# A change to a kernel

A Trainium2 kernel in raw Bass. Each change is traced through the code before it is run; then its result is given, and at the end why.

## The inputs

From the reference program:

~~~python
kernel_name = 'mk_decoder_postln_d1_seqx_r8_62f7e4'
~~~

The reference program's inputs, by name, type and shape:

~~~text
x: float32 [32, 128, 128]
ctx_1024: float32 [32, 128, 128]
mask_BxS2_ik1: int32 [32, 128]
L0_attn_ln1_g: float32 [128]
L0_attn_ln1_b: float32 [128]
L0_attn_ln2_g: float32 [128]
L0_attn_ln2_b: float32 [128]
L0_attn_ln3_g: float32 [128]
L0_attn_ln3_b: float32 [128]
L0_attn_w_pot: float32 [128, 2]
L0_attn_b_pot: float32 [2]
L0_attn_w_bk: float32 [2, 128]
L0_attn_b_bk: float32 [128]
L0_attn_w_qkv: float32 [128, 1536]
L0_attn_b_qkv: float32 [1536]
L0_attn_w_out: float32 [512, 128]
L0_attn_b_out: float32 [128]
L0_attn_w_ff1: float32 [128, 512]
L0_attn_b_ff1: float32 [512]
L0_attn_w_ff2: float32 [512, 128]
L0_attn_b_ff2: float32 [128]
L0_xattn_Wq: float32 [128, 128]
L0_xattn_bq: float32 [128]
L0_xattn_Wk: float32 [128, 128]
L0_xattn_bk: float32 [128]
L0_xattn_Wv: float32 [128, 128]
L0_xattn_bv: float32 [128]
L0_xattn_Wo: float32 [128, 128]
L0_xattn_bo: float32 [128]
L0_ffn_Wr: float32 [8, 128]
L0_ffn_W1: float32 [8, 512, 128]
L0_ffn_b1: float32 [8, 512]
L0_ffn_W2: float32 [8, 128, 512]
L0_ffn_b2: float32 [8, 128]
~~~

## The kernel

This version passes the check below. Parts that the changes do not touch are left out, as marked.

~~~python
from contextlib import ExitStack
import numpy as np
import concourse.bass as bass
from concourse import mybir
F32 = mybir.dt.float32
BF16 = mybir.dt.bfloat16
U32 = mybir.dt.uint32
F32R = mybir.dt.float32r
I32 = mybir.dt.int32
ALU = mybir.AluOpType
ACT = mybir.ActivationFunctionType
AX = mybir.AxisListType
P = 128
SEQS = 32
T = 4
G = SEQS // T
GT = T * P
HEADS, HD = 8, 64
PAIRS = HEADS // 2
XH, XD = 16, 8
XC = XH // 4
FF = 512
FC = FF // P
# ... lines 24 to 26 left out
UNROLL = 4
REGION = (SEQS + TILES - SEQS * TOPK + 1) * P
ETA, DT, GAMMA_FLOOR, EPS = 0.1, 0.01, 0.1, 1e-5
XSCALE = XD ** -0.5
MASKED = -100.0
CL = 8
CN = P // CL
# ... lines 34 to 40 stand in the diff
        if t + 1 < T:
            jobs += [f"mx{t + 1}i{i}" for i in range(4)] + [f"k{t + 1}"]
        jobs += [f"st{t}i{i}" for i in range(4)]
        if t + 1 < T:
            jobs += [f"mT{t + 1}"]
# ... lines 46 to 57 stand in the diff
NTH = {name: sum(BANK[m] == BANK[name] for m in JOBS[:n]) for n, name in enumerate(JOBS)}
PER_GROUP = [sum(1 for b in BANK.values() if b == n) for n in range(NB)]
NTH_FIRST = {name: sum(BANK[m] == BANK[name] for m in AHEAD[:n]) for n, name in enumerate(AHEAD)}
FIRST = [sum(BANK[m] == n for m in AHEAD) for n in range(NB)]
def bass_decoder(nc, A):
    ctx = ExitStack()
    with ctx:
        def sb(name, shape, dt=F32):
            return ctx.enter_context(nc.sbuf_tensor(name, shape, dt))
        def sem(name):
            return ctx.enter_context(nc.semaphore(name))
        bank = [ctx.enter_context(nc.psum_tensor(f"bank{n}", [P, 512], F32)) for n in range(NB)]
# ... lines 70 to 73 left out
        after = sb("after", [P, P])
# ... lines 75 to 84 stand in the diff
        w_pot, b_pot = sb("w_pot", [P, 2]), sb("b_pot", [1, 2])
# ... lines 86 to 98 left out
        w_ff1 = sb("w_ff1", [P, FF])
# ... lines 100 to 109 stand in the diff
        wr_t = sb("wr_t", [P, EXP])
# ... lines 111 to 119 left out
        zeros = sb("zeros", [P, P])
# ... lines 121 to 136 left out
        negmax = [sb(f"negmax{n}", [P, 4, 32]) for n in range(2)]
# ... lines 138 to 143 stand in the diff
        zpot_row = sb("zpot_row", [2, SEQS * P])
# ... lines 145 to 183 left out
        xnT = sb("xnT", [P, GT])
# ... lines 185 to 190 left out
        decay = sb("decay", [P, T, P])
# ... lines 192 to 194 left out
        at = [mix[:, 1, n * GT * 2:(n + 1) * GT * 2].rearrange("p (r a n) -> p r a n", r=2, a=PAIRS)
              for n in range(2)]
        hebT = [sb(f"hebT{n}", [P, PAIRS, P]) for n in range(2)]
        hT = sb("hT", [P, FC, GT])
# ... lines 199 to 206 stand in the diff
        rsum = sb("rsum", [P, T, XH])
        cx = sb("cx", [P, T, XH, XD])
        cxT = sb("cxT", [P, GT])
# ... lines 210 to 238 left out
        part = [xf, xab]
        out_tiles = [x2, xb]
        full = [sem(f"bank{n}_full") for n in range(NB)]
        free = [sem(f"bank{n}_drained") for n in range(NB)]
# ... lines 243 to 247 left out
        ctx_loaded = sem("ctx_loaded")
        zseq_loaded = sem("zseq_loaded")
        mask_loaded, maskb_ready = sem("mask_loaded"), sem("maskb_ready")
        pool_const = sem("pool_const")
# ... lines 252 to 262 left out
        folded = sem("folded")
# ... lines 264 to 271 left out
        rstd_ready = sem("rstd_ready")
# ... lines 273 to 280 stand in the diff
        places_ready = sem("places_ready")
# ... lines 282 to 312 left out
        def take(pe, g, name):
            b = BANK[name]
            pe.wait_ge(free[b], nth(g, name) + 1)
            return bank[b]
        def filled(eng, g, name):
            b = BANK[name]
            eng.wait_ge(full[b], nth(g, name) + 1)
            return bank[b]
        def drained(eng, g, name):
            eng.wait_ge(free[BANK[name]], nth(g, name) + 2)
        def pad(eng, experts):
            for e in experts:
                n_pad = 1 if e < EXP - 1 else TILES - SEQS * TOPK + 1
                end = eng.value_load(ends_i[0:1, e:e + 1], min_val=e * REGION, max_val=e * REGION + SEQS * P)
                eng.dma_start(xs[bass.ds(end, n_pad * P), :].rearrange("(a p) n -> p a n", p=P),
                              zeros[:, :].unsqueeze(1).broadcast_to([P, n_pad, P])).then_inc(padded, 16)
# ... lines 329 to 336 left out
        LOADS = [
# ... lines 338 to 342 left out
            (w_bk_bc[:, 1, :], A["w_bk"][1:2, :].broadcast_to([P, P])),
            (b_bk_bc[:, :], A["b_bk"].broadcast_to([P, P])),
            (w_qkv[:, :], A["w_qkv"]), (b_qk[:, :], A["b_qk"]), (b_v_row[:, :], A["b_v"]),
# ... lines 346 to 355 stand in the diff
            (home_all[:, :, :], A["home"]), (home_now[:, :, :], A["home"][:, 0:T, :]),
            (slot_u[:, :, :], A["no_slot"]),
            (slot_base[:, :], A["slot_base"].broadcast_to([P, EXP])),
# ... lines 359 to 364 left out
        def _(sp):
            for dst, src in PRE_LOADS:
                sp.dma_start(dst, src).then_inc(pre_loaded, 16)
            for q in range(4):
                part = slice(q * 2 * GT, (q + 1) * 2 * GT)
                sp.dma_start(xT_all[:, part], A["xT"][:, part]).then_inc(xT_loaded[q], 16)
            for q in range(4):
                sp.dma_start(x_all[:, 8 * q:8 * q + 8, :],
                             A["x"][:, 8 * q:8 * q + 8, :]).then_inc(x_loaded[q], 16)
            for dst, src in LOADS:
# ... lines 375 to 394 stand in the diff
                return sp.value_load(tab[0:1, 1, bass.ds(j, 1)], min_val=0, max_val=EXP * REGION - P)
# ... lines 396 to 398 left out
            rows = [row_of(n) for n in range(UNROLL)]
            sp.wait_ge(padded, 16 * EXP)
            sp.wait_ge(scattered, 16 * SEQS * TOPK)
            def row_in(j, n, row):
                sp.wait_ge(turned, j + 1)
                sp.sem_inc(sp_held, 1)
                sp.dma_start(xt[n % UNROLL], xs[bass.ds(row, P), :]).then_inc(x_in[n % UNROLL], 16)
            def home_of(n, row, pace):
# ... lines 407 to 409 left out
                sp.dma_start(home[:, n:n + 1], homes[bass.ds(row, P), :]).then_inc(home_in[n], 16)
# ... lines 411 to 448 left out
        def _(act):
# ... lines 450 to 459 left out
            for dst, src in EXPERT_LOADS:
                act.dma_start(dst, src).then_inc(experts_loaded, 16)
# ... lines 462 to 466 left out
            nc.scalar.activation(zabs[:, :], zln[:, :], ACT.Ln, bias=1.0).then_inc(zln_ready, 1)
            act.wait_ge(bias_ready, 4)
            act.wait_ge(folded, 12)
            def drain(g, name, dst, func=ACT.Copy, bias=None, scale=1.0, src=None):
# ... lines 471 to 473 left out
                nc.scalar.activation(dst, src_ap, func, scale=scale, **kw).then_inc(free[BANK[name]], 1)
            def turned_and_decay(g):
                drain(g, "xh2T", xqT[:, :])
# ... lines 477 to 520 stand in the diff
                        drain(g, f"st{t}i{i}", pT[t % 2][:, i, :, :].rearrange("p c n -> p (c n)"), ACT.Exp)
# ... lines 522 to 524 left out
                drain(g, "cxT", cxT[:, :])
# ... lines 526 to 533 stand in the diff
            def gelu(j, n):
                act.wait_ge(h_mm, j + 1 + 2)
                act.wait_ge(y_mm, j + 1)
                for c in range(FC):
                    ins = nc.scalar.activation(hx[n][:, c, :], bank[2 + n][:, c * P:(c + 1) * P], ACT.Gelu,
                                               bias=w1c[n][:, FF + c:FF + c + 1])
# ... lines 540 to 572 left out
        def _(pool):
            nc.gpsimd.memset(ones[:, :], 1.0).then_inc(pool_const, 1)
            nc.gpsimd.memset(mean_w[:, :], 1.0 / P).then_inc(pool_const, 1)
            nc.gpsimd.memset(minus_half[:, :], -0.5).then_inc(pool_const, 1)
            nc.gpsimd.memset(Y[:, 0:2, :, :, :], 0.0).then_inc(pool_const, 1)
            nc.gpsimd.memset(S[:, 0, :], 0.0).then_inc(pool_const, 1)
            nc.gpsimd.memset(vpad[:, :, :, :], 0.0).then_inc(pool_const, 1)
            nc.gpsimd.memset(zeros[:, :], 0.0).then_inc(pool_const, 1)
            nc.gpsimd.memset(ones_b[:, :], 1.0).then_inc(pool_const, 1)
            for n in range(2):
                nc.gpsimd.memset(negmax[n][:, :, :], 0.0).then_inc(pool_const, 1)
            pool.wait_ge(pool_const, 10)
            nc.gpsimd.memset(Y[:, 0, 0, 0, :], 1.0).then_inc(pool_const, 1)
            nc.gpsimd.memset(Y[:, 1, 1, 0, :], 1.0).then_inc(pool_const, 1)
            nc.gpsimd.memset(S[:, 0, 2:3], 1.0).then_inc(pool_const, 1)
            nc.gpsimd.memset(vpad[:, :, :, XD:XD + 1], 1.0).then_inc(pool_const, 1)
# ... lines 589 to 595 left out
                                    ).then_inc(cols_ready, 1)
# ... lines 597 to 603 stand in the diff
            nc.gpsimd.tensor_copy(tri_b[:, :], tri[:, :]).then_inc(folded, 1)
            nc.gpsimd.tensor_copy(counts[:, :], slot_base[:, :]).then_inc(folded, 1)
            nc.gpsimd.memset(x_all[:, SEQS:, :], 0.0).then_inc(folded, 1)
            pool.wait_ge(bias_mm, 3)
            pool.sem_inc(pool_held, 1)
            nc.gpsimd.tensor_scalar(w_qkv[:, :], w_qkv[:, :], ln2_g[:, 0:1], None, ALU.mult).then_inc(folded, 1)
            nc.gpsimd.tensor_scalar(w_ff1[:, :], w_ff1[:, :], ln3_g[:, 0:1], None, ALU.mult).then_inc(folded, 1)
# ... lines 611 to 623 left out
            def first_sums(k):
                nc.gpsimd.tensor_tensor(
                    xbk[:, :, :], x_all[:, bass.ds(k * T, T), :],
                    b_bk_bc[:, :].unsqueeze(1).broadcast_to([P, T, P]), ALU.add).then_inc(xbk_ready, 1)
                nc.gpsimd.tensor_tensor(
                    cumg[:, :, :], gamma[:, bass.ds(k * T, T)].unsqueeze(2).broadcast_to([P, T, P]),
                    tri[:, :].unsqueeze(1).broadcast_to([P, T, P]), ALU.mult).then_inc(cumg_ready, 1)
# ... lines 631 to 733 left out
        def _(dve):
            nc.vector.memset(gamma[:, SEQS:], 0.0).then_inc(scan_link, 1)
            nc.vector.memset(green[:, :, SEQS:], 0.0).then_inc(scan_link, 1)
            dve.wait_ge(pre_loaded, 16 * len(PRE_LOADS))
            dve.wait_ge(pool_const, 14)
            nc.vector.tensor_scalar(w_potg[:, :], w_pot[:, :], ln1_g[:, 0:1], None, ALU.mult
                                    ).then_inc(wpotg_ready, 1)
            nc.vector.tensor_scalar(lnb_cols[:, 0, :], ones[:, :], ln1_b[:, 0:1], None, ALU.mult
                                    ).then_inc(lnb_ready, 1)
            dve.wait_ge(wmean_mm, 1)
            nc.vector.tensor_tensor(w_potc[:, :], w_potg[:, :], bank[2][:, 0:2], ALU.subtract
# ... lines 745 to 752 left out
            for n in range(SEQS):
                last = nc.vector.bn_aggr(mv1[:, n, :], st1[:, n, :])
            last.then_inc(mv1_ready, 1)
# ... lines 756 to 758 left out
            nc.vector.tensor_tensor(
                zpot[:, :, :], bank[4][:, 0:2 * SEQS].rearrange("p (a s) -> p a s", a=2),
                rstd1[:, :].unsqueeze(1).broadcast_to([P, 2, SEQS]), ALU.mult).then_inc(zlink, 1)
# ... lines 762 to 785 left out
            rows = 2 * SEQS
# ... lines 787 to 833 left out
            def v3(buf):
# ... lines 835 to 855 left out
            link(nc.vector.tensor_tensor(green[:, 0, 0:SEQS], den[:, 0, :], gb[:, :], ALU.mult))
# ... lines 857 to 865 stand in the diff
            dve.wait_ge(bias_mm, 2)
# ... lines 867 to 871 left out
            def ln_stats(g, stage, t, src):
                dve.wait_ge(sum_ready, ln_nth(g, stage, t) + 1)
                nc.vector.bn_stats(stats[:, t, :], src).then_inc(bn_ready, 1)
# ... lines 875 to 902 left out
            def keys(g, p):
                b = filled(dve, g, f"k{p}")
                nc.vector.tensor_scalar(kT[:, p, :], b[:, :], bg_qk[:, PAIRS + p:PAIRS + p + 1], None,
                                        ALU.add).then_inc(free[BANK[f"k{p}"]], 1)
            def values(g, t):
                b = filled(dve, g, f"v{t}")
                nc.vector.tensor_tensor(v_sb[:, t, :], b[:, :], bg_v[:, :], ALU.add
                                        ).then_inc(free[BANK[f"v{t}"]], 1)
            def decayed(g, t):
                if t == 0:
                    drained(dve, g, "decay")
                for r in range(2):
                    b = filled(dve, g, f"at{t}r{r}")
                    nc.vector.tensor_tensor(
# ... lines 917 to 931 stand in the diff
                keys(None, p)
            for t in range(T):
# ... lines 934 to 941 stand in the diff
                        dve.wait_ge(x1b_ready, g + 1)
                    b = filled(dve, g, f"wo{t}")
                    nc.vector.tensor_tensor(x2[:, t, :], b[:, 0:P], x1b[:, t, :], ALU.add
                                            ).then_inc(free[BANK[f"wo{t}"]], 1)
                    drained(dve, g, f"wo{t}")
                    dve.sem_inc(sum_ready, 1)
# ... lines 948 to 959 stand in the diff
                ln_apply(g, LN3, 2, x2[:, 2, :], xn[:, 2, :])
                ln_apply(g, LN3, 3, x2[:, 3, :], xn[:, 3, :])
                first_sums(g, g + 1)
                def residual(name, dst, other):
                    b = filled(dve, g, name)
                    nc.vector.tensor_tensor(dst, b[:, 0:P], other, ALU.add).then_inc(free[BANK[name]], 1)
                def residual_stats(stage, name, t, src):
                    drained(dve, g, name)
# ... lines 968 to 976 left out
                def maxima(t):
                    for i in range(4):
                        b = filled(dve, g, f"mx{t}i{i}")
                        nc.vector.tensor_reduce(
                            negmax[t % 2][:, i, 28:28 + XC], b[:, :].rearrange("p (c n) -> p c n", c=XC),
                            AX.X, ALU.max, negate=True).then_inc(free[BANK[f"mx{t}i{i}"]], 1)
# ... lines 983 to 985 left out
                    nc.vector.tensor_tensor(
                        qm[t % 2][:, :, :], b[:, 0:P].unsqueeze(1).broadcast_to([P, XC, P]),
                        qr[:, :, t * P:(t + 1) * P].bitcast(F32), ALU.add).then_inc(free[BANK[f"mT{t}"]], 1)
                def normalise(t):
                    b = filled(dve, g, f"ctT{t}")
                    heads = b[:, :].rearrange("p (h n) -> p h n", n=32)
                    nc.vector.reciprocal(rsum[:, t, :], heads[:, :, XD]).then_inc(rsum_ready, 1)
                    dve.wait_ge(rsum_ready, g * T + t + 1)
                    nc.vector.tensor_tensor(
# ... lines 995 to 1003 stand in the diff
                        maxima(t + 1)
# ... lines 1005 to 1022 left out
                nc.vector.tensor_copy(lg[:, :, :].rearrange("p t e -> p (t e)"), b[:, 0:T * EXP]
                                      ).then_inc(free[BANK["rl"]], 1)
                drained(dve, g, "rl")
# ... lines 1026 to 1050 left out
                dve.wait_ge(route_link, g * 6 + 5)
                nc.vector.reciprocal(gate_all[:, bass.ds(g * T, T), 0], wsum[:, :])
# ... lines 1053 to 1059 stand in the diff
                    counts[:, :].unsqueeze(1).broadcast_to([P, T, EXP]), ALU.add).then_inc(places_ready, 1)
                dve.wait_ge(places_ready, g * 3 + 1)
                nc.vector.tensor_tensor(counts[:, :], counts[:, :], b[:, T * EXP:T * EXP + EXP], ALU.add
                                        ).then_inc(free[BANK["rank"]], 1)
                for k in range(TOPK):
                    ins = nc.vector.tensor_tensor(picked[:, :, k, :], onehot[:, :, k, :], places[:, :, :],
# ... lines 1066 to 1069 left out
                                        ).then_inc(places_ready, 1)
# ... lines 1071 to 1077 stand in the diff
                ins.then_inc(table_link, 1)
                dve.wait_ge(table_link, tl[0])
            drained(dve, G - 1, "rank")
# ... lines 1081 to 1166 left out
        @block.tensor
        def _(pe):
            mm = nc.tensor.matmul
            pe.wait_ge(pre_loaded, 16 * len(PRE_LOADS))
            pe.wait_ge(pool_const, 14)
            pe.wait_ge(wpotg_ready, 1)
            mm(bank[2][:, 0:2], mean_w[:, :], w_potg[:, :], start=True, stop=True).then_inc(wmean_mm, 1)
            pe.wait_ge(lnb_ready, 1)
            mm(bank[3][:, 0:2], lnb_cols[:, 0, :], w_pot[:, :], start=True, stop=False)
            mm(bank[3][:, 0:2], ones[0:1, :], b_pot[:, :], start=False, stop=True).then_inc(potbias_mm, 1)
# ... lines 1177 to 1188 left out
            for part in range(2):
                for way, perm in enumerate((ident, antid)):
                    last = mm(bank[5][SEQS * way:SEQS * way + SEQS, P * part:P * part + P],
                              diag[:, part, :], perm[:, :], start=True, stop=True)
            last.then_inc(drow_mm, 1)
            pe.wait_ge(weights_loaded, 16 * len(LOADS))
            for j in range(2 * PAIRS):
                last = mm(bank[7][:, j:j + 1], w_qkv[:, j * P:(j + 1) * P], ln2_b[:, :], start=True, stop=True)
            last.then_inc(bias_mm, 1)
            pe.wait_ge(cols_ready, 2)
            mm(bank[2][:, :], lnb_cols[:, 1, :], w_qkv[:, 2 * FF:3 * FF], start=True, stop=False)
            mm(bank[2][:, :], ones[0:1, :], b_v_row[:, :], start=False, stop=True).then_inc(bias_mm, 1)
            for j in range(FC):
                last = mm(bank[3][:, j:j + 1], w_ff1[:, j * P:(j + 1) * P], ln3_b[:, :], start=True, stop=True)
# ... lines 1203 to 1206 left out
            for part in range(2):
                o = bank[6][:, SEQS * part:SEQS * part + SEQS]
                mm(o, frac[0:2 * SEQS, part, :], fold_id[:, :], start=True, stop=False)
                last = mm(o, d_row[0:SEQS, part, :], neg_id[:, :], start=False, stop=True)
# ... lines 1211 to 1215 left out
            def done(ins, name):
                ins.then_inc(full[BANK[name]], 1)
# ... lines 1218 to 1226 left out
            def wide(g, name, lhsT, rhs):
                b = take(pe, g, name)
                done(mm(b[:, :], lhsT, rhs, start=True, stop=True), name)
# ... lines 1230 to 1238 left out
            def queries(g, p):
                if p == 0:
                    drained(pe, g, "xh2T")
# ... lines 1242 to 1246 left out
            def all_drained(g, names):
                order = NTH_FIRST if g is None else NTH
                for name in names:
                    if not any(BANK[m] == BANK[name] and order[m] > order[name] for m in names):
                        drained(pe, g, name)
            def scores(g, t, r):
# ... lines 1253 to 1255 left out
                rows = slice(HD * r, HD * r + HD)
                for p in range(PAIRS):
# ... lines 1258 to 1270 stand in the diff
            for p in range(PAIRS):
# ... lines 1272 to 1274 left out
                values(None, t)
# ... lines 1276 to 1283 stand in the diff
                    b = take(pe, g, f"hpv{t}")
                    for r in range(2):
                        if t >= 2:
                            drained(pe, g, f"at{t}r{r}")
# ... lines 1288 to 1292 left out
                def heb_out(t):
                    drained(pe, g, f"hpv{t}")
# ... lines 1295 to 1298 left out
                    done(ins, f"wo{t}")
# ... lines 1300 to 1313 stand in the diff
                b = take(pe, g, "cv")
# ... lines 1315 to 1318 left out
                drained(pe, g, "xh3T")
                for c in range(FC):
                    wide(g, f"ff1c{c}", w_ff1[:, tile(c)], xnT[:, :])
                for t in range(T):
                    b = take(pe, g, f"ff2t{t}")
                    for c in range(FC):
                        if t == 0:
                            drained(pe, g, f"ff1c{c}")
                        ins = mm(b[:, 0:P], hT[:, c, tile(t)], w_ff2[:, c, :], start=(c == 0),
                                 stop=(c == FC - 1))
                    done(ins, f"ff2t{t}")
# ... lines 1330 to 1343 stand in the diff
                        for c in range(XC):
                            ins = mm(b[:, tile(c)], qr[rows, c, tile(t)], kr[rows, c, tile(t)],
                                     start=True, stop=True)
                        done(ins, f"mx{t}i{i}")
                def turn_max(t):
                    for i in range(4):
                        drained(pe, g, f"mx{t}i{i}")
# ... lines 1351 to 1353 left out
                def key_scores(t):
                    drained(pe, g, f"mT{t}")
                    for i in range(4):
                        b = take(pe, g, f"st{t}i{i}")
                        rows = slice(32 * i, 32 * i + 32)
# ... lines 1359 to 1362 left out
                def attend(t):
                    b = take(pe, g, f"xpv{t}")
                    for i in range(4):
                        drained(pe, g, f"st{t}i{i}")
# ... lines 1367 to 1391 left out
                for t in range(T):
                    drained(pe, g, f"ctT{t}")
# ... lines 1394 to 1397 left out
                drained(pe, g, "cxT")
                for t in range(T):
                    b = take(pe, g, f"xo{t}")
                    done(mm(b[:, 0:P], cxT[:, tile(t)], wo_t[:, :], start=True, stop=True), f"xo{t}")
# ... lines 1402 to 1408 stand in the diff
                b = take(pe, g, "rl")
# ... lines 1410 to 1422 left out
                for t in range(T):
# ... lines 1424 to 1430 stand in the diff
            pe.wait_ge(table_ready, 1)
# ... lines 1432 to 1472 left out
def host_layout(inp):
# ... lines 1474 to 1495 stand in the diff
        "ctxT": c(f["ctx_1024"].reshape(SEQS * P, P).T), "mask": c(f["mask_BxS2_ik1"].reshape(1, -1)),
        "w_pot": f["L0_attn_w_pot"], "b_pot": f["L0_attn_b_pot"].reshape(1, 2),
        "ln1_g": f["L0_attn_ln1_g"].reshape(P, 1), "ln1_b": f["L0_attn_ln1_b"].reshape(P, 1),
        "ln2_g": f["L0_attn_ln2_g"].reshape(P, 1), "ln2_b": f["L0_attn_ln2_b"].reshape(P, 1),
        "ln3_g": f["L0_attn_ln3_g"].reshape(P, 1), "ln3_b": f["L0_attn_ln3_b"].reshape(P, 1),
        "ident": np.eye(P, dtype=np.float32), "antid": c(np.eye(P, dtype=np.float32)[::-1]),
# ... lines 1502 to 1508 stand in the diff
        "b_v": c(b[2 * FF:].reshape(1, FF)),
        "w_out": c(f["L0_attn_w_out"].reshape(PAIRS, P, P).transpose(1, 0, 2)),
        "b_out": f["L0_attn_b_out"].reshape(1, P),
# ... lines 1512 to 1522 stand in the diff
        "w1_t": c(np.concatenate([f["L0_ffn_W1"].transpose(2, 0, 1),
                                  f["L0_ffn_b1"].reshape(EXP, FC, P).transpose(2, 0, 1)], axis=2)),
# ... lines 1525 to 1533 left out
def kernel(**inputs):
# ... lines 1535 to 1538 left out
    A = {k[3:]: nc.dram_tensor(k, v.shape, mybir.dt.from_np(v.dtype), kind="ExternalInput").ap()
         for k, v in arrays.items()}
    A["out"] = nc.dram_tensor("out", (P, SEQS, P), F32, kind="ExternalOutput").ap()
# ... lines 1542 to 1544 left out
~~~

## The check

Each version is built for the chip and then run in the instruction-level simulator with its race detector on. The run must end, and the outputs must be finite and agree with the reference within bounds. A version can fail by a data race, a semaphore race, a deadlock, NaN or inf, wrong values, a read of memory that it has not written, or a refusal by the build. The simulator fills memory that was never written with NaN and refuses most reads of bytes that still belong to an earlier tile. The race detector takes semaphore waits and drains, with what follows from them, as order. Queue order serves between TensorE's matmuls and transposes, except in the row-tile case below; on another engine it does not order a compute instruction's write after an earlier compute instruction's read, whatever the distance. It also counts as data races, when nothing orders them, two engines on one PSUM bank and 32-partition quadrant, reads included; two matmuls from different row tiles of one tiling mode into one bank and quadrant; and two Pool instructions in which different Q7 cores both read or both write the same 16 partitions, the cores being counted from each operand's start partition. A wait on an engine's compute instruction covers its earlier compute instructions. Most reads of SBUF or PSUM bytes last written under another tensor's name are refused, padding included.

## Change 1, to the kernel above

~~~diff
--- before.py
+++ after.py
@@ -34,7 +34,7 @@
 FAR = 1.0e5
 AHEAD = (["xh2T", "decay"] + [f"{n}{p}" for p in range(PAIRS) for n in ("q", "k")]
          + [f"v{t}" for t in range(T)] + [f"at{t}r{r}" for t in range(2) for r in range(2)]
-         + ["kp0", "kp1"])
+         + ["kf"])
 def attention_jobs():
     jobs = [f"mx0i{i}" for i in range(4)] + ["q1", "mT0"]
     for t in range(T):
@@ -46,12 +46,12 @@
         jobs += [f"xpv{t}", ("q2", "q3", "v0", "v1")[t], f"ctT{t}"]
     return jobs
 JOBS = (
-    ["hpv0", "at2r0", "at2r1", "kp2", "hpv1", "wo0", "at3r0", "at3r1", "hpv2", "wo1",
-     "kp3", "hpv3", "wo2", "wo3", "cv", "xh3T"]
+    ["hpv0", "at2r0", "at2r1"] + [f"ks{c}" for c in range(XC)] + ["hpv1", "wo0", "at3r0", "at3r1", "hpv2",
+     "wo1", "hpv3", "wo2", "wo3", "cv", "xh3T"]
     + [f"ff1c{c}" for c in range(FC)] + [f"ff2t{t}" for t in range(T)]
-    + ["xh2T", "decay", "xaT"] + [f"qp{c}" for c in range(XC)] + ["q0", "k0"]
+    + ["xh2T", "decay", "xaT", "qf", "q0", "k0"] + [f"qs{c}" for c in range(XC)]
     + attention_jobs() + ["cxT", "v2"] + [f"xo{t}" for t in range(T)]
-    + ["v3", "at0r0", "at0r1", "kp0", "xbT", "at1r0", "rl", "at1r1", "rank", "kp1"]
+    + ["v3", "at0r0", "at0r1", "kf", "xbT", "at1r0", "rl", "at1r1", "rank"]
 )
 NB = 8
 BANK = {name: n % NB for n, name in enumerate(JOBS)}
@@ -75,10 +75,10 @@
         ident_b = sb("ident_b", [P, P], BF16)
         future_b = sb("future_b", [P, P], BF16)
         ones = sb("ones", [P, P])
-        pos_only = sb("pos_only", [1, P])
-        pos_only_b = sb("pos_only_b", [1, P], BF16)
-        mask_i = sb("mask_i", [1, GT], I32)
-        mask_b = sb("mask_b", [1, GT], BF16)
+        pos_only = sb("pos_only", [P, P])
+        pos_only_b = sb("pos_only_b", [P, P], BF16)
+        mask_i = sb("mask_i", [P, GT], I32)
+        mask_b = sb("mask_b", [P, GT], BF16)
         ln1_g, ln1_b = sb("ln1_g", [P, 1]), sb("ln1_b", [P, 1])
         ln2_g, ln2_b = sb("ln2_g", [P, 1]), sb("ln2_b", [P, 1])
         ln3_g, ln3_b = sb("ln3_g", [P, 1]), sb("ln3_b", [P, 1])
@@ -100,10 +100,10 @@
         b_ff1, bg_ff1 = sb("b_ff1", [P, FC]), sb("bg_ff1", [P, FC])
         w_ff2 = sb("w_ff2", [P, FC, P])
         b_ff2_bc = sb("b_ff2_bc", [P, P])
-        wq_pad, wk_pad = sb("wq_pad", [P, XC, P]), sb("wk_pad", [P, XC, P])
-        bq_pad, bk_pad = sb("bq_pad", [P, XC]), sb("bk_pad", [P, XC])
+        wq_t, wk_t = sb("wq_t", [P, P]), sb("wk_t", [P, P])
+        bq_col, bk_col = sb("bq_col", [P, 1]), sb("bk_col", [P, 1])
         q_ones, k_ones = sb("q_ones", [P, XC]), sb("k_ones", [P, XC])
-        low_rows = sb("low_rows", [P, 2])
+        place_r = sb("place_r", [P, 4, P], F32R)
         wv_t, wo_t = sb("wv_t", [P, P]), sb("wo_t", [P, P])
         bv_col, bo_row = sb("bv_col", [P, 1]), sb("bo_row", [1, P])
         bo_bc = sb("bo_bc", [P, P])
@@ -138,6 +138,7 @@
         group_ctx, ctx = ctx, ctx.enter_context(ExitStack())
         xT_all = sb("xT_all", [P, SEQS * P])
         future = sb("future", [P, P])
+        place = sb("place", [P, 4, P])
         st1 = sb("st1", [P, SEQS, 6])
         mv1 = sb("mv1", [P, SEQS, 2])
         rstd1 = sb("rstd1", [P, SEQS])
@@ -199,8 +200,7 @@
         ctxT = sb("ctxT", [P, GT])
         xa = sb("xa", [P, T, P])
         xab = sb("xab", [P, T, P])
-        qp = kp = hT
-        high = [sb(f"high{n}", [P, GT], F32R) for n in range(2)]
+        high, low = sb("high", [P, GT], F32R), sb("low", [P, GT], F32R)
         qr, kr = sb("qr", [P, XC, GT], F32R), sb("kr", [P, XC, GT], F32R)
         qm = [sb(f"qm{n}", [P, XC, P], F32R) for n in range(2)]
         cT = [sb(f"cT{n}", [P, XC, P]) for n in range(2)]
@@ -273,8 +273,7 @@
         xn_ready = sem("xn_ready")
         x1b_ready, xf_ready, xsum_ready, xab_ready = (
             sem("x1b_ready"), sem("xf_ready"), sem("xsum_ready"), sem("xab_ready"))
-        qhigh_ready, khigh_ready = sem("qhigh_ready"), sem("khigh_ready")
-        qr_ready, kr_ready = sem("qr_ready"), sem("kr_ready")
+        high_ready, low_ready = sem("high_ready"), sem("low_ready")
         negmax_ready = sem("negmax_ready")
         rsum_ready = sem("rsum_ready")
         below_ready, ratio_ready, route_link = sem("below_ready"), sem("ratio_ready"), sem("route_link")
@@ -346,10 +345,10 @@
             (w_out[:, :, :], A["w_out"]), (b_out_bc[:, :], A["b_out"].broadcast_to([P, P])),
             (w_ff1[:, :], A["w_ff1"]), (b_ff1[:, :], A["b_ff1"]), (w_ff2[:, :, :], A["w_ff2"]),
             (b_ff2_bc[:, :], A["b_ff2"].broadcast_to([P, P])),
-            (wq_pad[:, :, :], A["wq_pad"]), (wk_pad[:, :, :], A["wk_pad"]),
-            (bq_pad[:, :], A["bq_pad"]), (bk_pad[:, :], A["bk_pad"]),
+            (wq_t[:, :], A["wq_t"]), (wk_t[:, :], A["wk_t"]),
+            (bq_col[:, :], A["bq"]), (bk_col[:, :], A["bk"]),
             (q_ones[:, :], A["q_ones"]), (k_ones[:, :], A["k_ones"]),
-            (low_rows[:, :], A["low_rows"]),
+            (place[:, :, :], A["place"]),
             (wv_t[:, :], A["wv_t"]), (wo_t[:, :], A["wo_t"]), (bv_col[:, :], A["bv"]),
             (bo_row[:, :], A["bo"]), (wr_t[:, :], A["wr_t"]),
             (iota_e[:, :], A["iota_e"].broadcast_to([P, EXP])), (iota_t[:, :], A["iota_t"]),
@@ -375,20 +374,23 @@
                 sp.dma_start(dst, src).then_inc(weights_loaded, 16)
             sp.dma_start(homes[0:EXP * REGION, :].rearrange("(p n) a -> p (n a)", p=P), A["spare"].rearrange("(p n) a -> p (n a)", p=P)
                          ).then_inc(spare_filled, 16)
+            def load_mask(at):
+                sp.dma_start(mask_i[0:P:32, :], A["mask"][:, bass.ds(at, GT)].broadcast_to([4, GT])
+                             ).then_inc(mask_loaded, 16)
             sp.wait_ge(green_ready, 1)
             sp.dma_start(ctxT[:, :], A["ctxT"][:, 0:GT]).then_inc(ctx_loaded, 16)
-            sp.dma_start(mask_i[:, :], A["mask"][:, 0:GT]).then_inc(mask_loaded, 16)
+            load_mask(0)
             with sp.Fori(0, G - 1) as g:
                 filled(sp, g, "cv")
                 sp.dma_start(ctxT[:, :], A["ctxT"][:, bass.ds(g * GT + GT, GT)]).then_inc(ctx_loaded, 16)
-                sp.dma_start(mask_i[:, :], A["mask"][:, bass.ds(g * GT + GT, GT)]).then_inc(mask_loaded, 16)
+                load_mask(g * GT + GT)
                 sp.wait_ge(home_scattered, g * (16 * T * TOPK) + 16 * T * TOPK)
                 sp.sem_inc(home_free, 1)
                 sp.wait_ge(scattered, g * (16 * T * TOPK) + 16 * T * TOPK)
                 sp.sem_inc(xb_free, 1)
             filled(sp, G - 1, "cv")
             sp.dma_start(ctxT[:, :], A["ctxT"][:, 0:GT]).then_inc(ctx_loaded, 16)
-            sp.dma_start(mask_i[:, :], A["mask"][:, 0:GT]).then_inc(mask_loaded, 16)
+            load_mask(0)
             sp.wait_ge(home_scattered, 16 * SEQS * TOPK)
             sp.sem_inc(home_free, 1)
             def row_of(j):
@@ -477,44 +479,44 @@
                 drain(g, "decay", decay[:, :, :].rearrange("p t n -> p (t n)"), ACT.Exp, scale=-DT)
             def queries(g, p):
                 drain(g, f"q{p}", qT[:, p, :], ACT.Identity, bias=bg_qk[:, p:p + 1])
-            def split(g, k, name, c, full, bias, high_ready, before):
+            def high_part(g, k, name, bias, use, last):
                 b = filled(act, g, name)
-                if before is not None:
-                    act.wait_ge(*before)
-                nc.scalar.activation(high[c % 2][:, :], b[:, :], ACT.Identity, bias=bias
-                                     ).then_inc(high_ready, 1)
-                nc.scalar.activation(full, b[:, :], ACT.Identity, bias=bias
-                                     ).then_inc(free[BANK[name]], 1)
-            def split_keys(g, k, c):
-                if c >= 2:
-                    before = (kr_ready, k * XC + c - 1)
-                else:
-                    before = None if g is None else (qr_ready, g * XC + c + 3)
-                split(g, k, f"kp{c}", c, kp[:, c, :], bk_pad[:, c:c + 1], khigh_ready, before)
-            def split_queries(g, c):
-                before = (qr_ready, g * XC + c - 1) if c >= 2 else (kr_ready, g * XC + c + 3)
-                split(g, g, f"qp{c}", c, qp[:, c, :], bq_pad[:, c:c + 1], qhigh_ready, before)
+                if last is not None:
+                    drained(act, *last)
+                nc.scalar.activation(high[:, :], b[:, :], ACT.Identity, bias=bias).then_inc(high_ready, 1)
+            def keys_high(g, k):
+                high_part(g, k, "kf", bk_col[:, 0:1], 2 * k, None if g is None else (g, f"qs{XC - 1}"))
+            def queries_high(g):
+                high_part(g, g, "qf", bq_col[:, 0:1], 2 * g + 1, (g, f"ks{XC - 1}"))
+            def placed_keys(g, c):
+                b = filled(act, g, f"ks{c}")
+                nc.scalar.activation(kr[:, c, :], b[:, :], ACT.Identity, bias=k_ones[:, c:c + 1]
+                                     ).then_inc(free[BANK[f"ks{c}"]], 1)
+            def placed_queries(g, c):
+                b = filled(act, g, f"qs{c}")
+                nc.scalar.activation(qr[:, c, :], b[:, :], ACT.Identity, bias=q_ones[:, c:c + 1]
+                                     ).then_inc(free[BANK[f"qs{c}"]], 1)
             turned_and_decay(None)
             for p in range(PAIRS):
                 queries(None, p)
-            split_keys(None, 0, 0)
-            split_keys(None, 0, 1)
+            keys_high(None, 0)
             with act.Fori(0, G) as g:
                 for t in range(T):
                     drain(g, f"hpv{t}", hebT[t % 2][:, :, :].rearrange("p a n -> p (a n)"))
-                    if t in (0, 2):
-                        split_keys(g, g, 2 + t // 2)
+                    if t == 0:
+                        for c in range(XC):
+                            placed_keys(g, c)
                 drain(g, "cv", vpad[:, :, :, 0:XD].rearrange("p t h d -> p (t h) d"),
                       src=lambda b: b[:, :].rearrange("p (n d) -> p n d", d=XD))
                 drain(g, "xh3T", xnT[:, :])
-                act.wait_ge(kr_ready, g * XC + XC)
                 for c in range(FC):
                     drain(g, f"ff1c{c}", hT[:, c, :], ACT.Gelu_apprx_tanh, bias=bg_ff1[:, c:c + 1])
                 turned_and_decay(g)
                 drain(g, "xaT", xnT[:, :])
-                for c in range(XC):
-                    split_queries(g, c)
+                queries_high(g)
                 queries(g, 0)
+                for c in range(0, XC, 2):
+                    placed_queries(g, c)
                 queries(g, 1)
                 for t in range(T):
                     for i in range(4):
@@ -526,8 +528,7 @@
                 drain(g, "xbT", xnT[:, :])
                 act.wait_ge(below_ready, g + 1)
                 nc.scalar.activation(ratio[:, :], below[:, :], ACT.Exp).then_inc(ratio_ready, 1)
-                split_keys(g, g + 1, 0)
-                split_keys(g, g + 1, 1)
+                keys_high(g, g + 1)
             act.wait_ge(ends_ready, 1)
             pad(act, range(1, EXP, 2))
             act.sem_inc(gelu_done, 2)
@@ -597,7 +598,8 @@
             nc.gpsimd.tensor_scalar(lnb_cols[:, 2, :], ones[:, :], bv_col[:, 0:1], None, ALU.mult
                                     ).then_inc(cols_ready, 1)
             nc.gpsimd.tensor_scalar(w_out[:, :, :], w_out[:, :, :], ETA, None, ALU.mult).then_inc(folded, 1)
-            nc.gpsimd.tensor_scalar(wq_pad[:, :, :], wq_pad[:, :, :], XSCALE, None, ALU.mult).then_inc(folded, 1)
+            nc.gpsimd.tensor_scalar(wq_t[:, :], wq_t[:, :], XSCALE, None, ALU.mult).then_inc(folded, 1)
+            nc.gpsimd.tensor_copy(place_r[:, :, :], place[:, :, :]).then_inc(folded, 1)
             nc.gpsimd.tensor_copy(ident_b[:, :], ident[:, :]).then_inc(folded, 1)
             nc.gpsimd.tensor_copy(future_b[:, :], future[:, :]).then_inc(folded, 1)
             nc.gpsimd.tensor_copy(pos_only_b[:, :], pos_only[:, :]).then_inc(folded, 1)
@@ -857,9 +859,7 @@
             nc.vector.scalar_tensor_tensor(out=green[:, 1, 0:SEQS], in0=den[:, 1, :], scalar=-1.0,
                                            in1=gb[:, :], op0=ALU.mult, op1=ALU.mult).then_inc(green_ready, 1)
             dve.wait_ge(weights_loaded, 16 * len(LOADS))
-            nc.vector.scalar_tensor_tensor(out=bq_pad[:, :], in0=bq_pad[:, :], scalar=XSCALE, in1=q_ones[:, :],
-                                           op0=ALU.mult, op1=ALU.add).then_inc(folded, 1)
-            nc.vector.tensor_tensor(bk_pad[:, :], bk_pad[:, :], k_ones[:, :], ALU.add).then_inc(folded, 1)
+            nc.vector.tensor_scalar(bq_col[:, :], bq_col[:, :], XSCALE, None, ALU.mult).then_inc(folded, 1)
             dve.wait_ge(bias_mm, 1)
             nc.vector.tensor_tensor(bg_qk[:, :], bank[7][:, 0:2 * PAIRS], b_qk[:, :], ALU.add
                                     ).then_inc(bias_ready, 1)
@@ -917,15 +917,20 @@
                         at[t % 2][:, r, :, :], b[:, :].rearrange("p (a n) -> p a n", a=PAIRS),
                         decay[:, t, :].unsqueeze(1).broadcast_to([P, PAIRS, P]), ALU.mult
                     ).then_inc(free[BANK[f"at{t}r{r}"]], 1)
-            def split(g, k, name, which, c, full, out, high_ready, split_ready):
-                dve.wait_ge(high_ready, k * XC + c + 1)
-                drained(dve, g, name)
+            def low_part(g, name, bias, use):
+                b = filled(dve, g, name)
+                dve.wait_ge(high_ready, use + 1)
                 nc.vector.scalar_tensor_tensor(
-                    out=out, in0=high[c % 2][:, :].bitcast(F32),
-                    scalar=low_rows[:, which:which + 1], in1=full, op0=ALU.mult, op1=ALU.add
-                ).then_inc(split_ready, 1)
-            def split_keys(g, k, c):
-                split(g, k, f"kp{c}", 1, c, kp[:, c, :], kr[:, c, :], khigh_ready, kr_ready)
+                    out=low[:, :], in0=b[:, :], scalar=bias, in1=high[:, :].bitcast(F32),
+                    op0=ALU.add, op1=ALU.subtract).then_inc(free[BANK[name]], 1)
+            def keys_low(g, k):
+                low_part(g, "kf", bk_col[:, 0:1], 2 * k)
+            def queries_low(g):
+                low_part(g, "qf", bq_col[:, 0:1], 2 * g + 1)
+            def placed_queries(g, c):
+                b = filled(dve, g, f"qs{c}")
+                nc.vector.tensor_scalar(qr[:, c, :], b[:, :], q_ones[:, c:c + 1], None, ALU.add
+                                        ).then_inc(free[BANK[f"qs{c}"]], 1)
             dve.sem_inc(xb_free, 1)
             first_sums(None, 0)
             for p in range(PAIRS):
@@ -934,8 +939,7 @@
                 values(None, t)
             decayed(None, 0)
             decayed(None, 1)
-            split_keys(None, 0, 0)
-            split_keys(None, 0, 1)
+            keys_low(None, 0)
             with dve.Fori(0, G) as g:
                 def heb_sum(t):
                     if t == 0:
@@ -948,12 +952,10 @@
                     ln_stats(g, LN3, t, x2[:, t, :])
                     ln_moments(g, LN3, t)
                 decayed(g, 2)
-                split_keys(g, g, 2)
                 heb_sum(0)
                 decayed(g, 3)
                 heb_sum(1)
                 ln_apply(g, LN3, 0, x2[:, 0, :], xn[:, 0, :])
-                split_keys(g, g, 3)
                 heb_sum(2)
                 ln_apply(g, LN3, 1, x2[:, 1, :], xn[:, 1, :])
                 heb_sum(3)
@@ -995,9 +997,10 @@
                         cx[:, t, :, :], heads[:, :, 0:XD],
                         rsum[:, t, :].unsqueeze(2).broadcast_to([P, XH, XD]), ALU.mult
                     ).then_inc(free[BANK[f"ctT{t}"]], 1)
-                for c in range(XC):
-                    split(g, g, f"qp{c}", 0, c, qp[:, c, :], qr[:, c, :], qhigh_ready, qr_ready)
+                queries_low(g)
                 keys(g, 0)
+                for c in range(1, XC, 2):
+                    placed_queries(g, c)
                 maxima(0)
                 for t in range(T):
                     if t + 1 < T:
@@ -1053,7 +1056,7 @@
                 nc.vector.reciprocal(wrec[:, :], wsum[:, :]).then_inc(route_link, 1)
                 dve.wait_ge(route_link, g * 6 + 6)
                 nc.vector.tensor_tensor(gate_all[:, bass.ds(g * T, T), 1], ratio[:, :], wrec[:, :], ALU.mult)
-                split_keys(g, g + 1, 0)
+                keys_low(g, g + 1)
                 b = filled(dve, g, "rank")
                 nc.vector.tensor_tensor(
                     places[:, :, :], b[:, 0:T * EXP].rearrange("p (t e) -> p t e", t=T),
@@ -1071,7 +1074,6 @@
                 dve.wait_ge(places_ready, g * 3 + 3)
                 dve.wait_ge(home_free, g + 1)
                 nc.vector.tensor_copy(slot_u[:, :, :], slot_f[:, :, :]).then_inc(slot_ready, 1)
-                split_keys(g, g + 1, 1)
             tl = [0]
             def tlink(ins):
                 tl[0] += 1
@@ -1258,13 +1260,29 @@
                     ins = mm(b[:, tile(p)], kT[rows, p, tile(t)], qT[rows, p, tile(t)],
                              start=True, stop=True)
                 done(ins, f"at{t}r{r}")
-            def context_keys(g, k, c):
-                if c == 0:
-                    pe.wait_ge(ctx_loaded, k * 16 + 16)
-                    pe.wait_ge(maskb_ready, k + 1)
-                b = take(pe, g, f"kp{c}")
-                mm(b[:, :], wk_pad[:, c, :], ctxT[:, :], start=True, stop=False)
-                done(mm(b[:, :], pos_only_b[:, :], mask_b[:, :], start=False, stop=True), f"kp{c}")
+            def context_keys(g, k):
+                pe.wait_ge(ctx_loaded, k * 16 + 16)
+                wide(g, "kf", wk_t[:, :], ctxT[:, :])
+            def place_keys(g):
+                drained(pe, g, "kf")
+                pe.wait_ge(maskb_ready, g + 1)
+                b = [take(pe, g, f"ks{c}") for c in range(XC)]
+                for part, rows in enumerate((high, low)):
+                    for c in range(XC):
+                        r = slice(32 * c, 32 * c + 32)
+                        mm(b[c][:, :], place_r[r, 2 + part, :], rows[r, :], start=(part == 0), stop=False)
+                for c in range(XC):
+                    r = slice(32 * c, 32 * c + 1)
+                    done(mm(b[c][:, :], pos_only_b[r, :], mask_b[r, :], start=False, stop=True), f"ks{c}")
+            def place_queries(g):
+                drained(pe, g, "qf")
+                b = [take(pe, g, f"qs{c}") for c in range(XC)]
+                for part, rows in enumerate((high, low)):
+                    for c in range(XC):
+                        r = slice(32 * c, 32 * c + 32)
+                        ins = mm(b[c][:, :], place_r[r, part, :], rows[r, :], start=(part == 0), stop=(part == 1))
+                        if part == 1:
+                            done(ins, f"qs{c}")
             def ahead_drained(g):
                 all_drained(g, [f"v{t}" for t in range(T)] + [f"at{t}r{r}" for t in range(2) for r in range(2)])
             turn_and_decay(None, 0)
@@ -1276,8 +1294,7 @@
             for t in range(2):
                 for r in range(2):
                     scores(None, t, r)
-            context_keys(None, 0, 0)
-            context_keys(None, 0, 1)
+            context_keys(None, 0)
             ahead_drained(None)
             with pe.Fori(0, G) as g:
                 def weigh(t):
@@ -1300,14 +1317,13 @@
                 weigh(0)
                 scores(g, 2, 0)
                 scores(g, 2, 1)
-                context_keys(g, g, 2)
+                place_keys(g)
                 weigh(1)
                 heb_out(0)
                 scores(g, 3, 0)
                 scores(g, 3, 1)
                 weigh(2)
                 heb_out(1)
-                context_keys(g, g, 3)
                 weigh(3)
                 heb_out(2)
                 heb_out(3)
@@ -1330,14 +1346,16 @@
                 turn_and_decay(g, g + 1)
                 turn(g, "xaT", LNA, xa)
                 drained(pe, g, "xaT")
-                for c in range(XC):
-                    wide(g, f"qp{c}", wq_pad[:, c, :], xnT[:, :])
+                wide(g, "qf", wq_t[:, :], xnT[:, :])
                 queries(g, 0)
                 keys(g, 0)
+                place_queries(g)
                 def max_scores(t):
                     if t == 0:
-                        pe.wait_ge(qr_ready, g * XC + XC)
-                        pe.wait_ge(kr_ready, g * XC + XC)
+                        for c in range(XC):
+                            drained(pe, g, f"ks{c}")
+                        for c in range(XC):
+                            drained(pe, g, f"qs{c}")
                     for i in range(4):
                         b = take(pe, g, f"mx{t}i{i}")
                         rows = slice(32 * i, 32 * i + 32)
@@ -1402,7 +1420,7 @@
                 values(g, 3)
                 scores(g, 0, 0)
                 scores(g, 0, 1)
-                context_keys(g, g + 1, 0)
+                context_keys(g, g + 1)
                 turn(g, "xbT", LNB, xb)
                 scores(g, 1, 0)
                 drained(pe, g, "xbT")
@@ -1424,7 +1442,6 @@
                     ins = mm(b[:, T * EXP:T * EXP + EXP], ones_b[:, :], chosen[:, t, :], start=(t == 0),
                              stop=(t == T - 1))
                 done(ins, "rank")
-                context_keys(g, g + 1, 1)
                 ahead_drained(g)
             for b in range(NB):
                 pe.wait_ge(free[b], G * PER_GROUP[b] + FIRST[b] + 1)
@@ -1474,22 +1491,18 @@
     f = {k: np.asarray(v) for k, v in inp.items()}
     i128 = np.arange(P)
     c = np.ascontiguousarray
-    def quadrants(w):
-        src = w.reshape(XC, 4, XD, -1)
-        dst = np.zeros((XC, 4, 32, src.shape[-1]), w.dtype)
-        for n in range(3):
-            dst[:, :, n * XD:(n + 1) * XD] = src
-        return c(dst.reshape(XC, P, -1).transpose(2, 0, 1))
+    head, d = np.divmod(np.arange(32), XD)
+    place = np.zeros((XC, 32, 4, 4, 32), np.float32)
+    for which, copies in enumerate(((0, 1), (2,), (0, 2), (1,))):
+        for n in copies:
+            place[:, np.arange(32), which, head, n * XD + d] = 1.0
     row_one = np.zeros((4, 32, XC), np.float32)
     row_one[:, 24, :] = 1.0
     k_one = np.zeros((4, 32, XC), np.float32)
     for n in range(XC):
         k_one[:, 28 + n, n] = 1.0
-    pos = np.zeros((1, 4, 32), np.float32)
+    pos = np.zeros((P, 4, 32), np.float32)
     pos[:, :, 24] = MASKED
-    low = np.zeros((4, 32, 2), np.float32)
-    low[:, 16:24, 0] = -1.0
-    low[:, 8:16, 1] = -1.0
     b = f["L0_attn_b_qkv"]
     return {
         "x": c(f["x"].transpose(1, 0, 2)), "xT": c(f["x"].reshape(SEQS * P, P).T),
@@ -1502,7 +1515,7 @@
         "tri": (i128[:, None] <= i128[None, :]).astype(np.float32),
         "after": (i128[:, None] > i128[None, :]).astype(np.float32),
         "future": (i128[None, :] < i128[:, None]).astype(np.float32) * np.float32(FAR),
-        "pos_only": pos.reshape(1, P),
+        "pos_only": pos.reshape(P, P), "place": place.reshape(P, 4, P),
         "fold_id": c(np.tile(np.eye(SEQS, dtype=np.float32), (2, 1))),
         "w_bk": f["L0_attn_w_bk"], "b_bk": f["L0_attn_b_bk"].reshape(1, P),
         "w_qkv": f["L0_attn_w_qkv"], "b_qk": c(b[:2 * FF].reshape(2 * PAIRS, P).T),
@@ -1512,11 +1525,9 @@
         "w_ff1": f["L0_attn_w_ff1"], "b_ff1": c(f["L0_attn_b_ff1"].reshape(FC, P).T),
         "w_ff2": c(f["L0_attn_w_ff2"].reshape(FC, P, P).transpose(1, 0, 2)),
         "b_ff2": f["L0_attn_b_ff2"].reshape(1, P),
-        "wq_pad": quadrants(f["L0_xattn_Wq"]), "wk_pad": quadrants(f["L0_xattn_Wk"]),
-        "bq_pad": c(quadrants(f["L0_xattn_bq"].reshape(P, 1))[0].T),
-        "bk_pad": c(quadrants(f["L0_xattn_bk"].reshape(P, 1))[0].T),
+        "wq_t": c(f["L0_xattn_Wq"].T), "wk_t": c(f["L0_xattn_Wk"].T),
+        "bq": f["L0_xattn_bq"].reshape(P, 1), "bk": f["L0_xattn_bk"].reshape(P, 1),
         "q_ones": row_one.reshape(P, XC), "k_ones": k_one.reshape(P, XC),
-        "low_rows": low.reshape(P, 2),
         "wv_t": c(f["L0_xattn_Wv"].T), "wo_t": c(f["L0_xattn_Wo"].T),
         "bv": f["L0_xattn_bv"].reshape(P, 1), "bo": f["L0_xattn_bo"].reshape(1, P),
         "wr_t": c(f["L0_ffn_Wr"].T),
~~~

### Trace

1. Inventory, in the diff's order.
 - AHEAD: `kp0`, `kp1` become `kf`.
 - JOBS: `ks0..3` follow `at2r1`; `qf` precedes `q0`; `qs0..3` follow `k0`; one `kf` sits near the end. Most BANK and many NTH values shift.
 - `pos_only`, `pos_only_b`, `mask_i`, `mask_b` grow from 1 to 128 partitions.
 - `wq_t`, `wk_t`, `bq_col`, `bk_col`, `place_r`, `place` replace the padded weights and `low_rows`.
 - One `high` and one `low` replace two `high` tiles; `qp = kp = hT` goes.
 - `high_ready`, `low_ready` replace four semaphores.
 - SP: loads renamed; `load_mask` writes partitions 0, 32, 64, 96.
 - ACT: `high_part`, `placed_keys`, `placed_queries`; the `kr_ready` wait before GELU goes.
 - Pool: scales `wq_t`, copies `place` into `place_r`.
 - DVE: scales `bq_col`; `low_part`, `placed_queries`; split calls removed.
 - PE: `context_keys` fills `kf`; `place_keys` and `place_queries` are added; `max_scores` waits on bank drains.
 - Host: the `place` matrix, transposed weights, larger `pos`.

2. Bank numbers. JOBS positions: hpv0 0, at2r0 1, at2r1 2, ks0..3 3-6, hpv1 7, wo0 8, at3r0 9, at3r1 10, hpv2 11, wo1 12, hpv3 13, wo2 14, wo3 15, cv 16, xh3T 17, ff1c 18-21, ff2t 22-25, xh2T 26, decay 27, xaT 28, qf 29, q0 30, k0 31, qs0..3 32-35. The attention jobs run 36 to 87: six jobs first, then 13, 13, 13 and 7. Then cxT 88, v2 89, xo 90-93, v3 94, at0r0 95, at0r1 96, kf 97, xbT 98, at1r0 99, rl 100, at1r1 101, rank 102. The total is 103. `kf` takes bank 97 % 8 = 1. The PE issue order of weigh, scores, `place_keys`, `heb_out` agrees with the list.

3. Row tiles. Could two row tiles meet in one bank? In `place_keys` bank `b[c]` receives `place_r[r, 2 + part, :]` with r = 32c..32c+31, then `pos_only_b[r, :]` at partition 32c. Every matmul into `b[c]` starts at row 32c. Banks 3, 4, 5, 6 are distinct, and likewise 0..3 for `qs`. The group in each bank starts once with `start=(part == 0)`. No collision arises.

4. Placement values. `place` puts source row 8*head+d at column 32*head+8n+d. Query: high in copies 0, 1, low in copy 2. Key: high in copies 0, 2, low in copy 1. The products are hh, hl, lh, the same as the former `low_rows` arrangement (query low at 16:24, key low at 8:16). The ones come from `q_ones` at row 24 and `k_ones` at 28+n. The index expression has four adjacent advanced indices, so its shape [XC, 32] is legal. `low_part` computes (b + bias) - high. Values agree.

5. `folded`. ACT waits for 12. Pool gives w_out, wq_t, place_r, ident_b, future_b, pos_only_b, tri_b, counts, x_all, w_qkv, w_ff1: 11. DVE gives bq_col: 1. The sum is 12, the former figure (10 + 2).

6. Mask rows. `load_mask` writes four partitions of `mask_i`. Whether the conversion to `mask_b` reads all 128 stands in omitted lines, so no finding can rest on it. PE reads only rows 0, 32, 64, 96 of `mask_b`.

7. Reuse of `high`/`low`. `queries_high(g)` waits `drained(act, g, "ks3")`. ACT increments that bank on completion of the copy out, which follows the last `ks` matmul and so the earlier reads of `high` in PE order. `keys_high(g, g+1)` waits on `qs3` of the same trip, whose matmuls precede it. `low_part` waits for `high_ready`, itself behind those drains. Ordered.

8. The first wait in `place_keys(g)` is `drained(pe, g, "kf")`. Which `kf` does it name? The one it needs was made before the loop by `context_keys(None, 0)`, or at the end of trip g-1 by `context_keys(g, g + 1)` using that trip's counter. `drained` is `eng.wait_ge(free[BANK[name]], nth(g, name) + 2)`. The body of `nth` is omitted, but PER_GROUP, FIRST, NTH and the closing wait `G * PER_GROUP[b] + FIRST[b] + 1` show the numbering: g*PER_GROUP + FIRST + NTH, with a seed of one.

9. Numbers for trip 0. AHEAD jobs in bank 1 are v2 (89 % 8 = 1) and kf: FIRST[1] = 2. Jobs before kf in bank 1 are positions 1, 9, 17, 25, 33, 41, 49, 57, 65, 73, 81, 89: NTH = 12. So nth(0, "kf") = 14 and the wait is for free[1] >= 16. On arrival free[1] has seed 1, v2 and kf of the prologue, so 3, then at2r0 once DVE drains it, so 4. The next job in bank 1 is at3r0, issued by PE after `place_keys`. The count stays at 4.

10. Could another count apply, as for other loop-carried jobs? `at0`, `at1` and `v` are also made one trip ahead. Their waits are not in the consuming trip: `weigh` has `if t >= 2: drained(...)`, while `ahead_drained(None)` and `ahead_drained(g)` wait at the producing end. Those lists hold only `v` and `at`, not `kf`. All other uses agree that trip g's `kf` is the late one: `wide(g, "kf", ...)` takes it and `low_part(g, "kf", ...)` drains it, both near the trip's end. With the same g, `place_keys` names that later fill.

11. The cycle. PE at `place_keys(0)` waits for the drain of the kf that PE itself issues later through `context_keys(0, 1)`. DVE's `keys_low(0, 1)` waits in `filled` for that fill. ACT does hpv0, then stops in `placed_keys` at `filled(act, 0, "ks0")`. DVE stops at `filled` for wo0 in `heb_sum(0)`. Nobody else increments free[1]. Unavoidable in the first trip.

12. Remaining places. `max_scores` waits for all `ks` and `qs` drains within the same trip, so kr and qr are written. `hT` no longer aliases the key splits, so dropping the `kr_ready` wait before GELU exposes nothing. Space shrinks on the padded weights and grows by `place_r`; small.

13. Weighing. The certain fault is the same-trip wait on `kf` in `place_keys`: 16 against 4. The mask conversion is an unseen possibility. No race or wrong value was found in the printed lines. The forecast is a hang on trip 0.

Verdict before the run: it deadlocks (chance of passing: 4 in 100).

### Result

The version read memory that it had not written, or went out of bounds.

~~~text
RuntimeError: Attempt to read data for sbuf tensor mask_i (id: 16) accessed memory that's partially uninitialized
~~~

## Trying a fix

The message says that a read of `mask_i` met bytes partly never written. The change grew `mask_i` and `mask_b` from 1 to 128 partitions, but `load_mask` writes only `mask_i[0:P:32, :]`: partitions 0, 32, 64 and 96. The other 124 never get data. The conversion to `mask_b` is left out; it likely reads the whole tile, as step 6 suspected without making it a finding. The repair here fills every row before `mask_loaded` rises. Broadcasting the same mask row to P partitions in that one DMA covers all three calls and keeps the semaphore count. `pos_only` is whole from the host. The separate same-trip `kf` wait of steps 8 to 11 must go too: its drain belongs at the producing end, in `ahead_drained`.

~~~diff
--- before.py
+++ after.py
@@ -376,5 +376,5 @@
                          ).then_inc(spare_filled, 16)
             def load_mask(at):
-                sp.dma_start(mask_i[0:P:32, :], A["mask"][:, bass.ds(at, GT)].broadcast_to([4, GT])
+                sp.dma_start(mask_i[:, :], A["mask"][:, bass.ds(at, GT)].broadcast_to([P, GT])
                              ).then_inc(mask_loaded, 16)
             sp.wait_ge(green_ready, 1)
@@ -1265,5 +1265,4 @@
                 wide(g, "kf", wk_t[:, :], ctxT[:, :])
             def place_keys(g):
-                drained(pe, g, "kf")
                 pe.wait_ge(maskb_ready, g + 1)
                 b = [take(pe, g, f"ks{c}") for c in range(XC)]
@@ -1285,5 +1284,6 @@
                             done(ins, f"qs{c}")
             def ahead_drained(g):
-                all_drained(g, [f"v{t}" for t in range(T)] + [f"at{t}r{r}" for t in range(2) for r in range(2)])
+                all_drained(g, [f"v{t}" for t in range(T)] + [f"at{t}r{r}" for t in range(2) for r in range(2)]
+                            + ["kf"])
             turn_and_decay(None, 0)
             for p in range(PAIRS):
~~~

All 128 mask rows are now written, while PE still uses four. In the prologue `kf` needs free[1] >= 3, from the seed, v2 and kf; it also covers v2, which shares bank 1. In a trip `keys_low` precedes the `rank` drain, so the end wait can be met. The main risk is `place` sharing bytes with a group tile written early, since its layout is left out. A pass is likelier than not. Chance of passing: 77 in 100.

The patched version passed the check.

The run confirms that the patched version passes, with both faults of its cause mended together. The hang was never run alone, nor the patch on a chip. The whole-tile conversion was the try's guess at left-out lines. `ahead_drained(g)` orders more than needed: it holds the next trip's `hpv0` behind the `kf` drain. The next trip's take for `at2r0`, which PE reaches before `place_keys`, already waits for the same count, 13g + 16, so deleting the wait in `place_keys` was enough.

## Why change 1 failed

The check refuses most reads that touch a byte never written, whether or not a result uses it. Before the change `mask_i` had one partition and its load filled all of it, so no reader of the tile could meet an unwritten row.

PE reads `mask_b` only at rows 32c, and an elementwise conversion keeps partitions apart, so a chip would likely have been unharmed by the unwritten rows (not run). The mask half of the patch fills rows that no result uses, and so only quiets the check; the `kf` half removes the stall.

The `kf` wait breaks a second rule: a job issued one trip ahead carries the number of the trip that issues it. A wait with the consuming trip's g names the next fill, which the waiting engine has yet to issue. That stall would not depend on the check.

The trace in hindsight. Step 6 reached the place and dropped it: "stands in omitted lines, so no finding can rest on it". Yet the diff shows every changed line, and none is the conversion. An unchanged instruction that fitted a one-partition tile cannot name just rows 0, 32, 64 and 96. A `[:, :]` form reads the unwritten rows, while a row-0 form leaves rows of `mask_b` unwritten that PE reads. The message names `mask_i`, which points to the first form; with the second, PE would have stalled at the `kf` wait before it read `mask_b`.

Steps 8 to 11 survive a recount. The patched version has no such wait in `place_keys`; its prologue asks for 3, which the seed, `v2` and `kf` supply. The hang itself was never seen in a run.

Step 13 ranked it first. It did not consider that SP and the conversion do not depend on PE passing `place_keys`, so the bad read could stop the run before every engine was stuck.

To carry over. When a tile gains partitions and its load writes only some of them, compare the written rows with every reader, including unchanged whole-tile instructions whose footprint grows with the shape. A certain deadlock does not come first if another engine reaches a refused read before needing the stalled one.
